# A change to a kernel

A Trainium2 kernel in raw Bass. Each change is traced through the code before it is run; then its result is given, and at the end why.

## The inputs

From the reference program:

~~~python
kernel_name = 'mk_xattn_ffn_d1_seqx_r4_c2f571'
~~~

The reference program's inputs, by name, type and shape:

~~~text
x: float32 [8, 512, 512]
ctx_2048: float32 [8, 64, 512]
itok_Sx4_0_63: int32 [512, 4]
L0_xattn_desc_router: float32 [64, 512]
L0_xattn_W_q: float32 [512, 512]
L0_xattn_b_q: float32 [512]
L0_ffn_Wg: float32 [8, 512]
L0_ffn_W1: float32 [1792, 512]
L0_ffn_W2: float32 [512, 1792]
L0_ffn_W3: float32 [1792, 512]
L0_ffn_A1: float32 [8, 32, 512]
L0_ffn_B1: float32 [8, 1792, 32]
L0_ffn_A2: float32 [8, 32, 1792]
L0_ffn_B2: float32 [8, 512, 32]
L0_ffn_A3: float32 [8, 32, 512]
L0_ffn_B3: float32 [8, 1792, 32]
~~~

## The kernel

This version passes the check below. Parts that the changes do not touch are left out, as marked.

~~~python
import concourse.bass as bass
from concourse import mybir
from contextlib import ExitStack
P = 128
B, S, H, F = 8, 512, 512, 1792
N, TOK = 64, 4
E, R = 8, 32
ER = E * R
KC = H // P
TT = S // P
FC = F // P
PAIRS = FC // 2
# ... lines 13 to 21 left out
NCLASS = 8
# ... lines 23 to 34 left out
UPB, DNB, LORA = 2 * KC * P, H, 2 * 2 * P
# ... lines 36 to 57 left out
def dn_loads_at(b, n):
    return len(HALVES) * ((b - 1) * PAIRS + n)
def a_loads_at(b):
    return len(HALVES) * (b - FIRST_FINE + 1)
def b2_loads_at(b):
    return len(HALVES) * (b - FIRST_FINE + 1)
def masks_at(b):
    return 4 * b
def gs_at(b):
    return sum(1 if fine(x) else 2 for x in range(b))
def a_tiles(b):
    return 0 if b == B else 2 if fine(b) else 4
def pair_tiles(b):
    return len(parts(b)) + TT
DP_AT = [4]
for _b in range(B):
    DP_AT.append(DP_AT[-1] + PAIRS * pair_tiles(_b) + a_tiles(_b + 1))
def dp_pair(b, g):
    return DP_AT[b] + g * pair_tiles(b) + (a_tiles(b + 1) if g == PAIRS - 1 else 0)
def dp_o(b, g, i):
    return dp_pair(b, g) + len(parts(b)) + i
def dp_a(b, t):
    return t if b == 0 else dp_pair(b - 1, PAIRS - 1) - a_tiles(b) + t
def dp_a_last(b):
    return dp_a(b, a_tiles(b) - 1)
DP_LATE = dp_a(1, 0)
def dp_bank(k):
    if 4 <= k < DP_LATE:
        return k % 2
    return k % 3 if k < 4 else (k - DP_LATE) % 3
DP_FREE_AT = [max([q + 1 for q in range(k) if dp_bank(q) == dp_bank(k)], default=0) for k in range(DP_AT[-1])]
W_FIRST = 10
def stands(c, u):
    return c >= 2 if u >= 3 else 1 <= c < FC - 1
def made_in(c, u):
    return c + 1 if u < 3 else c
def soon(b, c):
    return b == 0 and c % 2 == 1 and stands(c, 3)
W_ORDER = [(c, u) for c in range(2) for u in range(5)]
W_ORDER += [(made_in(c, u), u) for c in range(FC) for u in range(5) if stands(c, u)]
W_AT = {x: n for n, x in enumerate(W_ORDER)}
W_PIECES = len(W_ORDER)
def w_piece(c, u):
    return W_AT[made_in(c, u), u]
def w_up_ready(c):
    return W_AT[c, 2] + 1
def w_dn_ready(c):
    return W_AT[c, 4] + 1
W_FREE = {}
for _c in range(FC):
    for _u in range(5):
        if stands(_c, _u):
            _same = [w_piece(c, u) for c in range(FC) for u in range(5)
                     if stands(c, u) and (u == 4) == (_u == 4) and w_piece(c, u) < w_piece(_c, _u)]
            W_FREE[_c, _u] = max(_same) + 1 if _same else 0
W_WIDTH = (H, H, LORA, H, ER)
def down_in(b, c):
    last = FC - 4 if late(b) else FC - 2
    return c // 2 - 1 if c % 2 == 0 and 2 <= c <= last else None
def late(b):
    return b > 0
def begun(b):
    return 1 <= b < B
# ... lines 121 to 126 stand in the diff
GROUP_IN = {hi: g for g, (lo, hi) in enumerate(GROUPS[:-1])}
PAD = 8
def group_of(g):
    lo, hi = GROUPS[g]
    return lo * TT, (hi - lo) * TT
def squares_a_at(b):
    return TT * (b + 1) if b < 2 else 2 * TT * b
def squares_b_at(b):
    return 2 * TT * (b + 2) - 2 if b < B - 2 else TT * (B + b + 1)
def masked_units(b):
    if fine(b):
        return [(s, m, s, 0) for s in range(2) for m in range(2)]
    if pure(b):
        return [(2 * m + 1, m, s, 0) for m in range(2) for s in range(2)]
    return [(t, t // 2, s, t % 2) for t in range(4) for s in range(2)]
def stack(m):
    return [slice(x * P // 2, (x + 1) * P // 2) for x in (m, 1 - m)]
UNIT_AT = [0]
for _b in range(B):
    UNIT_AT.append(UNIT_AT[-1] + len(masked_units(_b)))
def last_of_tile(units, n):
    return n + 1 == len(units) or units[n + 1][0] != units[n][0]
def frees_tile(b, n):
    return b < MIXED and last_of_tile(masked_units(b), n)
def lows_at(b, n):
    return sum(not frees_tile(x, i) for x in range(b + 1) for i in range(n + 1 if x == b else len(masked_units(x))))
def build(nc, io, out):
    def dram(name, shape, dt=f32):
        return nc.dram_tensor(name, shape, dt, kind="Internal").ap()
    upb_scr, upl_scr = dram("upb_scr", (FC, P, 2 * UPB)), dram("upl_scr", (FC, 2 * WIN, 2 * 2 * P))
    dnb_scr, dnl_scr = dram("dnb_scr", (FC, P, 2 * DNB)), dram("dnl_scr", (FC, 2, P, 2 * P))
    dnw_scr = dram("dnw_scr", (FC, 2 * PITCH, P, 2, 2 * R))
    a_scr, b2_scr = dram("a_scr", (2 * PITCH, P, 2 * KC, 2, 2 * R)), dram("b2_scr", (2 * WIN, 2 * H))
    cls_scr, x1_scr = dram("cls_scr", (NCLASS * AREA, TABLE)), dram("x1_scr", (AREA, H))
    hot_scr, rw_scr = dram("hot_scr", (B, C_RW, S), bf16), dram("rw_scr", (B, 2, S))
    with ExitStack() as ctx:
        def sb(name, shape, dt=f32, at=ctx):
            return at.enter_context(nc.sbuf_tensor(name, shape, dt))
        def pair(name, shape, dt=f32):
            return [sb(f"{name}{j}", shape, dt) for j in range(2)]
        def sem(name):
            return ctx.enter_context(nc.semaphore(name))
        def bank(name):
            return ctx.enter_context(nc.psum_tensor(name, [P, 512], f32))
        ident = sb("ident", [P, P])
        A_sel = sb("A_sel", [P, 2, 2, KC, 2, P], f32r)
        B2_sel = sb("B2_sel", [P, 2, 2, H], f32r)
        upb, upl = [sb("upb0", [P, 2, 2, H], f32r)], [sb("upl0", [P, 2, 2, 2, P], f32r)]
        acc, tab = [sb("acc0", [P, TT, H])], pair("tab", [P, TT, TABLE])
        xn, xs = pair("xn", [P, H]), sb("xs", [P, KC, S])
        sel_t, hot_t = sb("sel_t", [TABLE, S]), sb("hot_t", [TABLE, S], bf16)
        spread = sb("spread", [2 * E, 4, P], bf16)
        idx, ids = sb("idx", [P, B * TT], u32), [sb(f"ids{j}", [P, TT], u32) for j in range(2)]
        picks = sb("picks", [P, 2 * (PURE + FINE)], i32)
        tsel = picks[:, 0:2 * PURE].rearrange("p (s j) -> p s j", s=2)
        window = picks[:, 2 * PURE:2 * (PURE + FINE)].rearrange("p (s j) -> p s j", s=2)
        natural = ExitStack()
        up_nat = sb("up_nat", [P, UPB + LORA], at=natural)
        dn_nat = sb("dn_nat", [P, DNB + ER], at=natural)
        with ExitStack() as early:
            def fr(name, shape, dt=f32):
                return sb(name, shape, dt, early)
            desc_nat, wg_nat, bq_nat = fr("desc_nat", [N, H]), fr("wg_nat", [E, H]), fr("bq_nat", [KC, P])
# ... lines 190 to 221 left out
            sw, gden, gw = fr("sw", [P, B * TT, 1]), fr("gden", [P, MOST, 1]), fr("gw", [P, MOST, 2])
            dw = fr("dw", [P, MOST, 1])
            c3 = [fr(f"c3_{g}", [P, PAD + group_of(g)[1], NCLASS]) for g in range(len(GROUPS))]
            pf = [fr(f"pf{x}", [P, PAD + TT, NCLASS]) for x in range(2)]
            m2 = fr("m2", [P, B * TT + 1, NCLASS])
            rank, pos = fr("rank", [P, MOST, NCLASS]), fr("pos", [P, MOST])
            pos_u = fr("pos_u", [P, B * TT], u32)
            cnt, over8, over3 = fr("cnt", [P, NCLASS]), fr("over8", [P, NCLASS, FINE]), fr("over3", [P, WIDE, PURE])
            full8, full3 = fr("full8", [P, NCLASS]), fr("full3", [P, WIDE])
            part = fr("part", [P, NCLASS, NCLASS])
            sum8, sum3, before8 = fr("sum8", [P, NCLASS + 1]), fr("sum3", [P, WIDE + 1]), fr("before8", [P, NCLASS + 1])
            took8, took3 = fr("took8", [P, NCLASS]), fr("took3", [P, WIDE])
            left8, left3, base8 = fr("left8", [P, NCLASS]), fr("left3", [P, WIDE]), fr("base8", [P, NCLASS])
            end3, pure8 = fr("end3", [P, WIDE]), fr("pure8", [P, NCLASS])
            lens, rows8, step = fr("lens", [P, NCLASS]), fr("rows8", [P, NCLASS]), fr("step", [P, NCLASS, NCLASS])
            ends, jump, jumps = fr("ends", [P, NCLASS + 1]), fr("jump", [P, NCLASS + 1]), fr("jumps", [P, NCLASS])
            past, moved = fr("past", [P, FINE_TILES, NCLASS]), fr("moved", [P, FINE_TILES])
            odd = fr("odd", [P, FINE, NCLASS - 1])
            iota_set, iota_exp, iota_cls = fr("iota_set", [P, N]), fr("iota_exp", [P, E]), fr("iota_cls", [P, NCLASS])
            area_at = fr("area_at", [P, NCLASS])
            tri, ones = fr("tri", [P, P]), fr("ones", [P, P])
            at_tile, sub_no = fr("at_tile", [P, FINE_TILES]), fr("sub_no", [P, FINE])
            lim, lim_e = fr("lim", [P, FINE]), fr("lim_e", [P, 3])
            upto, hops = fr("upto", [P, NCLASS, NCLASS]), fr("hops", [P, 2, NCLASS - 1])
        natural.close()
        upm, dnm = pair("upm", [P, 2, 2, 2, P], f32r), pair("dnm", [P, 2, 2, P], f32r)
        def up_tile(j, u, s):
            return (upm if u else upl)[j][:, s, :, :, :]
        def dn_base(b, g, j):
            if ending(b, g):
                return A_sel[:, 0, j, :, :, :].rearrange("p k s c -> p (k s c)").rearrange("p (s c) -> p s c", s=2)
            return dnb[j][:, :, :]
        def s_words(b, c):
            j = c % 2
            if ending(b, c // 2):
                return am_hi[:, 0, j, 1, :], am_lo[:, 0, j, 1, :]
            return s_hi[j][:, :], s_lo[j][:, :]
        def dn_tile(j, u, s):
            return (dnm if u else dnl)[j][:, s, :, :]
        upb.append(sb("upb1", [P, 2, 2, H], f32r))
        upl.append(sb("upl1", [P, 2, 2, 2, P], f32r))
        dnb, dnl = pair("dnb", [P, 2, DNB], f32r), pair("dnl", [P, 2, 2, P], f32r)
        xt_hi, xt_lo = sb("xt_hi", [P, KC, S], f32r), sb("xt_lo", [P, KC, S], f32r)
        am_hi, am_lo = sb("am_hi", [P, 2, 2, 2, S], f32r), sb("am_lo", [P, 2, 2, 2, S], f32r)
        mask = pair("mask", [P, 2, 2, S], bf16)
        rw = sb("rw", [P, 2, S])
        gate0, gate1 = pair("gate0_", [P, S]), pair("gate1_", [P, S])
        p_hi, p_lo = pair("p_hi", [P, S], f32r), pair("p_lo", [P, S], f32r)
        q_hi, q_lo = pair("q_hi", [P, S], f32r), pair("q_lo", [P, S], f32r)
        s_hi, s_lo = pair("s_hi", [P, S], f32r), pair("s_lo", [P, S], f32r)
        s_raw = sb("s_raw", [P, S])
        acc.append(sb("acc1", [P, TT, H]))
        g_acc = sb("g_acc", [P, 2, 2, S])
        def a_nat(m, a):
            return row[3][:, m * 2 + a, :]
        def up_from(c):
            return row[0][:, :, :].rearrange("p i c -> p (i c)")[:, 0:UPB + LORA] if c == 1 else up_nat
        def dn_from(c):
            return row[1][:, :, :].rearrange("p i c -> p (i c)")[:, 0:DNB + ER] if c == 1 else dn_nat
        def b2_nat(k):
            return row[4][:, :, :].rearrange("p i c -> p (i c)")[:, k * ER:(k + 1) * ER]
        xA, xA2, xB, xB2 = bank("xA"), bank("xA2"), bank("xB"), bank("xB2")
        dp = [bank(f"dp{i}") for i in range(3)]
        fb = bank("fb")
# ... lines 286 to 291 stand in the diff
        consts, desc_in, wq_in, tok_in = sem("consts"), sem("desc_in"), sem("wq_in"), sem("tok_in")
        a_in, b2_in, wg_in, ctx_in_s = sem("a_in"), sem("b2_in"), sem("wg_in"), sem("ctx_loaded")
        x_in = [sem(f"x_in{r}") for r in range(RING)]
        desc_ready, desc_done = sem("desc_ready"), sem("desc_done")
        sw_ready, sw_done, sum_ready, sum_done = sem("sw_ready"), sem("sw_done"), sem("sum_ready"), sem("sum_done")
        ctx_ready, ctx_done, cw_ready, cw_done = sem("ctx_ready"), sem("ctx_done"), sem("cw_ready"), sem("cw_done")
        order, order_z = sem("order"), sem("order_z")
        sq, ln_done = sem("sq"), sem("ln_done")
        ve_a, ve_b, rs_a_s, rs_b_s = sem("ve_a"), sem("ve_b"), sem("rs_a_done"), sem("rs_b_done")
        bias_used, rank_read = sem("bias_used"), sem("rank_read")
        rows_ready, rows_done = sem("rows_ready"), sem("rows_done")
        sct_ready, sct_done, tok_ready, tok_done = sem("sct_ready"), sem("sct_done"), sem("tok_ready"), sem("tok_done")
        gap_a, gap_b, eg_a_s, eg_b_s = sem("gap_a"), sem("gap_b"), sem("eg_a_done"), sem("eg_b_done")
        wd_done, wdt_ready, wdt_done = sem("wd_done"), sem("wdt_ready"), sem("wdt_done")
        mix_ready, x1_done, cwg_ready, cwg_done = sem("mix_ready"), sem("x1_done"), sem("cwg_ready"), sem("cwg_done")
        m2_done, rank_ready, pos_done, scat = sem("m2_done"), sem("rank_ready"), sem("pos_done"), sem("scat")
        cnt_ready, idx_done = sem("cnt_ready"), sem("idx_done")
        small_t, small_hi, small_lo = sem("small_t"), sem("small_hi"), sem("small_lo")
        up_nat_in, dn_nat_in, up_one_in, dn_one_in = sem("up_nat_in"), sem("dn_nat_in"), sem("up_one_in"), sem("dn_one_in")
        wt_ready, whi, wlo = sem("wt_ready"), sem("whi"), sem("wlo")
        ab_out = sem("ab_out")
        up_out = [sem(f"up_out{j}") for j in range(2)]
        dn_out = [sem(f"dn_out{j}") for j in range(2)]
        w1_in, w3_in = [sem(f"w1_in{j}") for j in range(2)], [sem(f"w3_in{j}") for j in range(2)]
        upl_in = [sem(f"upl_in{j}") for j in range(2)]
        dn_in = [sem(f"dn_in{j}") for j in range(2)]
        as_in, bs_in = sem("as_in"), sem("bs_in")
        tab_first, got_first = [sem(f"tab_first{i}") for i in range(TT)], [sem(f"got_first{i}") for i in range(TT)]
        ids_first = sem("ids_first")
        got, tab_in, ids_done, xr_done = sem("got"), sem("tab_in"), sem("ids_done"), sem("xr_done")
        xst_ready, xst_done = sem("xst_ready"), sem("xst_done")
        selt_ready, selt_done = sem("selt_ready"), sem("selt_done")
        x1_out, cls_zero = sem("x1_out"), sem("cls_zero")
        spread_made, mask_made, mask_taken = sem("spread_made"), sem("mask_made"), sem("mask_taken")
        plan_consts, eix_done, class_step = sem("plan_consts"), sem("eix_done"), sem("class_step")
        hot_out, rw_out, mask_in, rw_in = sem("hot_out"), sem("rw_out"), sem("mask_in"), sem("rw_in")
        xt_hi_done, xt_ready = sem("xt_hi_done"), sem("xt_ready")
        dp_ready, dp_free = sem("dp_ready"), sem("dp_free")
        am_raw, amh, am_low = sem("am_raw"), sem("amh"), sem("am_low")
        am_two, am_zero = sem("am_two"), sem("am_zero")
        x1base, x3base, seed1, seed3 = sem("x1base"), sem("x3base"), sem("seed1"), sem("seed3")
        x1a, x1b, x3a, x3b = sem("x1a"), sem("x1b"), sem("x3a"), sem("x3b")
        silu0, silu1 = sem("silu0"), sem("silu1")
        gate, p_done, q_done, s_done = sem("gate"), sem("p_done"), sem("q_done"), sem("s_done")
        ph, qh, sh, sl = sem("ph"), sem("qh"), sem("sh"), sem("sl")
        g_prod, g_done, gh, gl = sem("g_prod"), sem("g_done"), sem("gh"), sem("gl")
        y_out = sem("y_out")
        block = ctx.enter_context(nc.Block())
        xr = io["x"].rearrange("b (i p) h -> b p i h", p=P)
        out_rows = out.rearrange("b s h -> (b s) h")
        @block.sync
        def _(sp):
            def load_x(b):
                r = b % RING
                if b >= RING:
                    sp.wait_ge(x1_out, 16 * (b - RING + 1))
                    sp.wait_ge(sq, squares_b_at(b - RING))
                for i in range(TT):
                    sp.dma_start(row[r][:, i, :], xr[b, :, i, :]).then_inc(x_in[r], 16)
            def load_small():
                sp.wait_ge(x1_out, 16 * RING)
                sp.wait_ge(sq, squares_b_at(RING - 1))
                for m, name in enumerate(("A1", "A3")):
# ... lines 355 to 512 left out
            for b in range(1, B):
                load_dn(b, 0)
                for c in range(FC):
                    if c + 2 < FC:
                        load_up(b, c + 2)
                    elif b < B - 1:
# ... lines 519 to 531 left out
        def _(pool):
# ... lines 533 to 669 left out
            pool.memset(ident[:, :], 0.0).then_inc(consts, 1)
            pool.memset(ones[:, :], 1.0).then_inc(consts, 1)
            pool.wait_ge(consts, 2)
            pool.affine_select(out=ident[:, :], in_=ident[:, :], compare_op=ALU.not_equal, fill=1.0,
# ... lines 674 to 688 left out
            pool.memset(tbl[:, :, C_ID + 1:TABLE], 0.0).then_inc(consts, 1)
            pool.memset(m2[:, 0, :], 0.0).then_inc(consts, 1)
            for t in c3 + pf + pf_p:
                pool.memset(t[:, 0:PAD, :], 0.0).then_inc(consts, 1)
            pool.iota(lim_e[:, :], pattern=[[2, 3]], base=2, channel_multiplier=0,
                      allow_small_or_imprecise_dtypes=True).then_inc(plan_consts, 1)
            pool.iota(lim[:, :], pattern=[[SUB, FINE]], base=SUB, channel_multiplier=0,
                      allow_small_or_imprecise_dtypes=True).then_inc(plan_consts, 1)
            for t in (sum8, sum3, before8, ends, jump):
                pool.memset(t[:, 0:1], 0.0).then_inc(plan_consts, 1)
            pool.memset(upto[:, :, :], 1.0).then_inc(plan_consts, 1)
            pool.wait_ge(plan_consts, 8)
            pool.affine_select(out=upto[:, :, :], in_=upto[:, :, :], compare_op=ALU.is_ge, fill=0.0, base=0,
                               pattern=[[1, NCLASS], [-1, NCLASS]], channel_multiplier=0).then_inc(plan_consts, 1)
            for s in range(2):
                for k in range(NCLASS - 1):
                    pool.memset(hops[:, s, k:k + 1], float(SLOT_WIN[s][k + 1] - SLOT_WIN[s][k])).then_inc(plan_consts, 1)
            pool.memset(spread[:, :, :], 1.0).then_inc(spread_made, 1)
            pool.wait_ge(spread_made, 1)
            pool.affine_select(out=spread[:, :, :], in_=spread[:, :, :], compare_op=ALU.is_ge, fill=0.0,
                               base=0, pattern=[[P, 4], [1, P]], channel_multiplier=-R).then_inc(spread_made, 1)
            pool.wait_ge(spread_made, 2)
            pool.affine_select(out=spread[:, :, :], in_=spread[:, :, :], compare_op=ALU.is_ge, fill=0.0,
                               base=R - 1, pattern=[[-P, 4], [-1, P]], channel_multiplier=R).then_inc(spread_made, 1)
            pool.wait_ge(consts, 16 + len(c3 + pf + pf_p))
            pool.wait_ge(plan_consts, 9 + 2 * (NCLASS - 1))
            classes(0)
            scatter_rows(0, range(10))
            classes(1)
            scatter_rows(0, range(10, 4 * TT))
            for g in range(1, len(GROUPS)):
                scatter_rows(g, range(group_of(g)[1]))
            pool.wait_ge(scat, 16 * TT * B)
            pool.wait_ge(idx_done, 1)
            gather_tables(0)
            gather_rows(0)
            store_table(0)
            load_rw(0)
            for b in range(B):
                if b < B - 1:
                    if b + 1 in (MIXED, FIRST_FINE):
                        pool.wait_ge(idx_done, 4 if fine(b + 1) else 2)
                    gather_tables(b + 1)
                    gather_rows(b + 1)
                    store_table(b + 1)
                    load_masks(b + 1)
                    load_rw(b + 1)
                    if b + 1 == FIRST_FINE:
                        pool.wait_ge(x3b, FC * (b + 1))
                        pool.memset(am_lo[P // 2:P, :, :, 0, :].bitcast(f32), 0.0).then_inc(am_zero, 1)
                scatter_out(b)
            pool.wait_ge(y_out, 16 * TT * B)
        @block.tensor
        def _(pe):
            def product(dst, operands, start):
                passes = []
                for x in operands:
                    if len(x) == 4:
                        lh, ll, rh, rl = x
                        passes += [(lh, rh), (lh, rl), (ll, rh)]
                    else:
                        passes += [x]
                for y, (lhs, rhs) in enumerate(passes):
# ... lines 752 to 757 stand in the diff
                    if b == 1:
                        pe.wait_ge(ctx_done, i + 1)
                    elif b >= 2:
                        pe.wait_ge(x1_done, TT * (b - 2) + (i + 1))
                    for k in range(KC):
                        mm = pe.transpose(pt[i][:, k * P:(k + 1) * P], row[b % RING][:, i, k * P:(k + 1) * P],
                                          ident[:, :])
                    mm.then_inc(rows_ready, 1)
            def scores(b):
                for x in range(2):
                    pe.wait_ge(rows_done, TT * b + 2 * (x + 1))
                    if b:
                        pe.wait_ge(sct_done, b)
                    c = slice(x * 2 * P, (x + 1) * 2 * P)
                    for k in range(KC):
# ... lines 773 to 778 stand in the diff
                for i in range(TT):
                    mm = pe.transpose(p_tok[:, i * P:(i + 1) * P], sc_t[:, i * P:(i + 1) * P], ident[:, :])
                mm.then_inc(tok_ready, 1)
            def weights_front(b):
                pe.wait_ge(wd_done, b + 1)
                if b:
                    pe.wait_ge(wdt_done, b)
                for i in range(TT):
# ... lines 787 to 792 stand in the diff
                for i in range(TT):
                    pe.matmul(pt[i][:, :], wd_t[:, i * P:(i + 1) * P], ctx_in[:, b // 2, :], start=True, stop=True)\
                      .then_inc(mix_ready, 1)
            def turn_context():
                pe.wait_ge(ctx_in_s, 32)
                pe.wait_ge(rows_done, TT)
                for k in range(KC):
                    for c in range(B // 2):
                        mm = pe.transpose(pt[k][:, c * P:(c + 1) * P], ctx_in[:, c, k * P:(k + 1) * P], ident[:, :])
                    mm.then_inc(ctx_ready, 1)
            def context_products():
                for c in range(B // 2):
                    for k in range(KC):
                        mm = pe.matmul(p_misc[:, c * EX:(c + 1) * EX], ctx_t[:, k, c * P:(c + 1) * P],
                                       w_score[:, k, N:WS], start=(k == 0), stop=(k == KC - 1))
                mm.then_inc(cw_ready, 1)
            def mixture_logits(b):
                pe.wait_ge(cw_done, 1)
                if b:
                    pe.wait_ge(cwg_done, b)
                groups = sum(1 for t in GROUP_IN if t < b)
                if groups:
                    pe.wait_ge(rank_read, groups)
                for i in range(TT):
                    mm = pe.matmul(p_misc[:, i * EX:(i + 1) * EX], wd_t[:, i * P:(i + 1) * P],
                                   cw[:, b // 2 * EX:(b // 2 + 1) * EX], start=True, stop=True)
                mm.then_inc(cwg_ready, 1)
            def ranks(g):
                first, n = group_of(g)
                pe.wait_ge(m2_done, g + 1)
                if g < 2:
                    pe.wait_ge(cwg_done, GROUPS[g][1] + 1)
                elif g == 2:
                    pe.wait_ge(sct_done, B)
                else:
                    pe.wait_ge(tok_done, B)
                dst = rank_bank[g][:, P:P + n * NCLASS]
                pe.matmul(dst, tri[:, :], c3[g][:, PAD:PAD + n, :], start=True, stop=False)
                pe.matmul(dst, ones[:, :], m2[:, first:first + n, :], start=False, stop=True).then_inc(rank_ready, 1)
            pe.wait_ge(consts, 3)
            pe.wait_ge(desc_in, 32)
            for k in range(KC):
                pe.transpose(p_misc[:, k * N:(k + 1) * N], desc_nat[:, k * P:(k + 1) * P], ident[0:N, 0:N])
            pe.transpose(p_misc[:, KC * N:KC * N + KC], bq_nat[:, :], ident[0:KC, 0:KC])
            pe.wait_ge(wg_in, 16)
            for k in range(KC):
                mm = pe.transpose(p_misc[:, 384 + k * E:384 + (k + 1) * E], wg_nat[:, k * P:(k + 1) * P],
                                  ident[0:E, 0:E])
            mm.then_inc(desc_ready, 1)
            pe.wait_ge(desc_done, 1)
            pe.wait_ge(wq_in, 16)
            for d in range(KC):
                for k in range(KC):
                    pe.matmul(p_sc[:, d * N:(d + 1) * N], wq_nat[:, k, d * P:(d + 1) * P], desc_t[:, k, :],
                              start=(k == 0), stop=(k == KC - 1))
            for k in range(KC):
                mm = pe.matmul(p_tok[:, 0:N], bq_wide[:, k, :], desc_t[:, k, :], start=(k == 0), stop=(k == KC - 1))
            mm.then_inc(sw_ready, 1)
            rows_front(0)
            pe.wait_ge(sw_done, 1)
            for k in range(KC):
                mm = pe.matmul(p_wd[:, 0:N + E], ones[:, :], w_score[:, k, 0:N + E], start=(k == 0),
                               stop=(k == KC - 1))
            mm.then_inc(sum_ready, 1)
            pe.wait_ge(sum_done, 1)
            scores(0)
            turn_context()
            pe.wait_ge(bias_used, 1)
            scores_back(0)
            for b in range(B):
                if b < B - 1:
# ... lines 864 to 871 stand in the diff
                    context_products()
                mixture_logits(b)
            ranks(2)
            pe.wait_ge(a_in, 32)
            pe.wait_ge(x1_done, TT * B)
            for u in range(4):
                for k in range(KC):
                    mm = pe.transpose(small_bank[u][:, k * P:(k + 1) * P], a_nat(u % 2, u // 2)[:, k * P:(k + 1) * P],
                                      ident[:, :])
                mm.then_inc(small_t, 1)
            ranks(3)
            pe.wait_ge(wdt_done, B)
            pe.matmul(p_wd[:, 0:NCLASS], ones[:, :], m2[:, B * TT, :], start=True, stop=True)\
              .then_inc(cnt_ready, 1)
            pe.wait_ge(b2_in, 64)
            for x in range(2):
                pe.wait_ge(rank_read, 3 + x)
                for k in range(KC):
                    mm = pe.transpose(small_bank[4 + x][:, k * P:(k + 1) * P], b2_nat(k)[:, x * P:(x + 1) * P],
                                      ident[:, :])
                mm.then_inc(small_t, 1)
            def piece(c, u, dst):
                if u == 2:
                    cols = [2 * H + m * ER + t * P for t in range(2) for m in range(2)]
                else:
                    at = H if u in (1, 4) else 0
                    cols = [at + q * P for q in range(W_WIDTH[u] // P)]
                src = up_from(c) if u < 3 else dn_from(c)
                for n, q in enumerate(cols):
                    mm = pe.transpose(dst[:, n * P:(n + 1) * P], src[:, q:q + P], ident[:, :])
                mm.then_inc(wt_ready, 1)
            for n, (c, u) in enumerate(W_ORDER[:W_FIRST]):
                if c == 1:
# ... lines 905 to 910 stand in the diff
                    pe.wait_ge(wlo, n - 3)
                piece(c, u, small_bank[n % 4])
            def weights_at(b, c, u):
                if b or not stands(c, u):
                    return
                if u == 4 and 6 <= c <= 9:
                    pe.wait_ge(xst_done, TT + c - 5)
                elif u == 4 and c in (2, 10):
                    pe.wait_ge(selt_done, 4 if c == 10 else 2)
                if W_FREE[c, u]:
                    pe.wait_ge(wlo, W_FREE[c, u])
                elif u == 0:
                    pe.wait_ge(dp_free, 3)
                if u < 3:
                    pe.wait_ge(up_nat_in, 64 * (c + 1))
                else:
                    pe.wait_ge(dn_nat_in, 32 * c)
                piece(made_in(c, u), u, w_bank(u))
            def turn_rows(b, i, dst):
                pe.wait_ge(xr_done, TT * b + (i + 1))
                for k in range(KC):
                    mm = pe.transpose(dst[:, k * P:(k + 1) * P], xn[i % 2][:, k * P:(k + 1) * P], ident[:, :])
                mm.then_inc(xst_ready, 1)
            def turn_table(b):
                if b:
                    pe.wait_ge(tab_in, 16 * TT * b)
                for i in range(TT):
                    if b == 0:
                        pe.wait_ge(tab_first[i], 16)
                    mm = pe.transpose(fb[0:TABLE, i * P:(i + 1) * P], tab[b % 2][:, i, :], ident[:, :])
                mm.then_inc(selt_ready, 1)
            def base(j, m):
                return [(upb[j][:, m, 0, k * P:(k + 1) * P], upb[j][:, m, 1, k * P:(k + 1) * P],
                         xt_hi[:, k, :], xt_lo[:, k, :]) for k in range(KC)]
            def lora(b, j, m, s, dst):
                if b < MIXED:
                    return product(dst[:, :], [(upl[j][:, t, 0, m, :], upl[j][:, t, 1, m, :], am_hi[:, m, s, t, :],
                                                am_lo[:, m, s, t, :]) for t in range(2)], False)
                for u in range(2):
                    w, c = up_tile(j, u, s), half(u)
                    if fine(b):
                        ops = [(w[:, 0, m, :], x[:, m, s, 0, c]) for x in (am_hi, am_lo)]
                    else:
                        ops = [(w[:, 0, m, :], w[:, 1, m, :], am_hi[:, m, s, 0, c], am_lo[:, m, s, 0, c])]
                    mm = product(dst[:, c], ops, False)
                return mm
            def dp_tile(k):
                if DP_FREE_AT[k]:
                    pe.wait_ge(dp_free, DP_FREE_AT[k])
                if k == DP_LATE + 2:
                    pe.wait_ge(wlo, w_piece(FC - 1, 3) + 1)
                return dp[dp_bank(k)]
            def a_tile(b, t):
                dst = dp_tile(dp_a(b, t))
                if fine(b):
                    pe.wait_ge(as_in, 16 * a_loads_at(b))
                    for u in range(2):
                        for k in range(KC):
                            if t == 0 and u == 0:
                                pe.wait_ge(xt_ready, b * KC + (k + 1))
                            mm = product(dst[:, half(u)], [(A_sel[:, u, t, k, 0, :], A_sel[:, u, t, k, 1, :],
                                                            xt_hi[:, k, half(u)], xt_lo[:, k, half(u)])], k == 0)
                    mm.then_inc(dp_ready, 1)
                    return
                m, x = t // 2, t % 2
                for k in range(KC):
                    if t == 0:
                        pe.wait_ge(xt_ready, b * KC + (k + 1) if b else TT)
                    mm = product(dst[:, :], [(A_sel[:, x, m, k, 0, :], A_sel[:, x, m, k, 1, :], xt_hi[:, k, :],
# ... lines 980 to 988 left out
            def down_g(b, g):
                k = dp_pair(b, g)
                for s, t in parts(b):
                    hi, lo = (q_hi, q_lo) if s else (p_hi, p_lo)
                    dst = dp_tile(k)
                    if b < MIXED:
                        mm = product(dst[:, :], [(dnl[j][:, t, 0, :], dnl[j][:, t, 1, :], hi[j][:, :], lo[j][:, :])
                                                 for j in range(2)], True)
                    else:
                        for u in range(2):
# ... lines 999 to 1004 left out
                            mm = product(dst[:, c], ops, True)
                    mm.then_inc(dp_ready, 1)
                    k += 1
            def down_o(b, g, i):
                dst = dp_tile(dp_o(b, g, i))
# ... lines 1010 to 1014 left out
                return product(dst[:, :], ops, True)
            def finish_o(b, i):
                c = slice(i * P, (i + 1) * P)
                dst = dp[dp_bank(dp_o(b, PAIRS - 1, i))]
                words = [(0, i // 2)] if fine(b) else [(t, t) for t in range(2)]
                product(dst[:, :], [(p_hi[x][:, c], p_lo[x][:, c], B2_sel[:, t, 0, :], B2_sel[:, t, 1, :])
# ... lines 1021 to 1028 left out
            def prepare_next(b, c):
                if b == B:
                    return
                if 6 <= c <= 9:
# ... lines 1033 to 1036 left out
                    if b == 1:
                        pe.wait_ge(wlo, w_dn_ready(c - 1))
                    turn_rows(b, i, fb)
                elif c == 10:
                    pe.wait_ge(xst_done, TT * b + TT)
                    if b == 1:
                        pe.wait_ge(wlo, w_dn_ready(c - 1))
                    turn_table(b)
            def x1_base(b, c):
                n, j = b * FC + c, c % 2
                if b:
                    pe.wait_ge(w1_in[j], 16 * ((b - 1) * PAIRS + c // 2 + 1))
                else:
                    pe.wait_ge(wlo, w_up_ready(c))
                if n:
                    pe.wait_ge(silu0, n)
                product(xA[:, :], base(j, 0), True).then_inc(x1base, 1)
            def chunk(b, c):
                n, j = b * FC + c, c % 2
                loads = (b - 1) * PAIRS + c // 2 + 1
                if c or not begun(b):
                    x1_base(b, c)
                weights_at(b, c, 0)
                if b:
                    pe.wait_ge(w3_in[j], 16 * loads)
                if n:
                    pe.wait_ge(p_done, n)
                product(xB[:, :], base(j, 1), True).then_inc(x3base, 1)
                weights_at(b, c, 1)
                if c == FC - 1 and late(b):
                    down_inputs(b, PAIRS - 2)
                    down_g(b, PAIRS - 2)
                    if b < B - 1:
                        down_os(b, PAIRS - 2)
                if c == 0 and b < MIXED:
                    pe.wait_ge(dp_free, dp_a_last(b) + 1)
                elif c == 0:
                    pe.wait_ge(am_low, lows_at(b, len(masked_units(b)) - 1))
                    if fine(b):
                        pe.wait_ge(am_two, 4 * (b - FIRST_FINE + 1))
                        pe.wait_ge(am_zero, 1)
                if b:
                    pe.wait_ge(upl_in[j], 16 * up_loads_at(b, c // 2 + 1))
                pe.wait_ge(seed1, n + 1)
                lora(b, j, 0, 0, xA).then_inc(x1a, 1)
                lora(b, j, 0, 1, xA2).then_inc(x1b, 1)
                weights_at(b, c, 2)
                prepare_next(b + 1, c)
                pe.wait_ge(seed3, n + 1)
                lora(b, j, 1, 0, xB).then_inc(x3a, 1)
                lora(b, j, 1, 1, xB2).then_inc(x3b, 1)
                if down_in(b, c) is not None:
                    down(b, down_in(b, c))
                elif (b, c) == (B - 1, FC - 1):
                    down_os(b, PAIRS - 2)
                weights_at(b, c, 3)
                weights_at(b, c, 4)
            turn_table(0)
            pe.wait_ge(spread_made, 3)
            pe.wait_ge(selt_done, 1)
            pe.wait_ge(wlo, W_FIRST)
            pe.wait_ge(small_lo, 6)
            for x in range(4):
# ... lines 1100 to 1108 stand in the diff
            for b in range(B):
                for c in range(FC):
                    chunk(b, c)
                if b < B - 1:
                    for t in range(a_tiles(b + 1)):
                        a_tile(b + 1, t)
                if begun(b + 1):
                    x1_base(b + 1, 0)
                down_inputs(b, PAIRS - 1)
                down_g(b, PAIRS - 1)
                for i in range(3):
                    down_o(b, PAIRS - 1, i)
                pe.wait_ge(gl, gs_at(b + 1))
                if fine(b):
                    pe.wait_ge(bs_in, 16 * b2_loads_at(b))
                for i in range(3):
                    finish_o(b, i)
                down_o(b, PAIRS - 1, 3)
                finish_o(b, 3)
        @block.scalar
        def _(act):
            squared, logs = [0], [0]
            def squares(src, out):
                n = squared[0]
                if n >= 4:
                    act.wait_ge(sq, n - 3)
                act.activation(junk[n % 4][:, :], src, ACT.Square, accum_out=out).then_inc(sq, 1)
                squared[0] += 1
            def squares_a(b, some):
                act.wait_ge(x_in[b % RING], 64 * (b // RING + 1))
                for i in some:
                    squares(row[b % RING][:, i, :], ssq_a[:, b, i:i + 1])
            def squares_b(b):
                for i in range(TT):
                    act.wait_ge(x1_done, TT * b + (i + 1))
                    squares(row[b % RING][:, i, :], ssq_b[:, b, i:i + 1])
            def inverse_root(b, v, ln, rs, ready, done):
                act.wait_ge(ready, b + 1)
                act.activation(ln[:, b, :], v[:, b, :], ACT.Ln).then_inc(ln_done, 1)
                logs[0] += 1
                act.wait_ge(ln_done, logs[0])
                act.activation(rs, ln[:, b, :], ACT.Exp, scale=-0.5).then_inc(done, 1)
            def take_rows(b, some):
                if b:
                    act.wait_ge(sct_ready, b)
                for i in some:
                    act.wait_ge(rows_ready, TT * b + (i + 1))
                    act.activation(xs_f[:, :, i * P:(i + 1) * P], pt[i][:, :].rearrange("p (k t) -> p k t", k=KC),
                                   ACT.Copy).then_inc(rows_done, 1)
            def take_scores(b):
                act.wait_ge(sct_ready, b + 1)
                if b:
                    act.wait_ge(tok_ready, b)
                act.activation(sc_t[:, :], p_sc[:, :], ACT.Copy).then_inc(sct_done, 1)
            def expo(b, gp, eg, ready, done, scale):
                act.wait_ge(ready, b + 1)
                act.activation(eg[:, b, :], gp[:, b, :], ACT.Exp, scale=scale).then_inc(done, 1)
            def take_weights(b):
                act.wait_ge(wdt_ready, b + 1)
                if b:
                    act.wait_ge(cwg_ready, b)
                act.activation(wd_t[:, :], p_wd[:, :], ACT.Copy).then_inc(wdt_done, 1)
            act.dma_start(desc_nat[:, :], io["desc"]).then_inc(desc_in, 16)
# ... lines 1172 to 1215 left out
            def piece_hi(n, c, u, src):
# ... lines 1217 to 1220 left out
                if u < 2:
                    dst, s = upb[j][:, u, 0, :], src[:, 0:H]
                elif u == 2:
                    dst = upl[j][:, :, 0, :, :]
                    s = src[:, :].rearrange("p (t m c) -> p t m c", t=2, m=2)
                elif u == 3:
                    dst, s = dnb[j][:, 0, :], src[:, 0:DNB]
                else:
                    dst, s = dnl[j][:, :, 0, :], src[:, 0:ER].rearrange("p (t c) -> p t c", t=2)
                act.activation(dst, s, ACT.Copy).then_inc(whi, 1)
# ... lines 1231 to 1233 left out
            def normal_row(b, i):
                if b == 0:
                    act.wait_ge(got_first[i], 16)
                elif i == 0:
# ... lines 1238 to 1253 left out
            def take_table(b):
# ... lines 1255 to 1260 left out
                act.activation(hot_t[:, :], fb[0:TABLE, :], ACT.Copy).then_inc(selt_done, 1)
                act.activation(sel_t[:, :], fb[0:TABLE, :], ACT.Copy).then_inc(selt_done, 1)
# ... lines 1263 to 1294 left out
            def prepare_next(b, c):
# ... lines 1296 to 1300 left out
                elif 6 <= c <= 9:
                    take_turned(b, c - 6, fb)
                    if c <= 7:
                        normal_row(b, c - 4)
                elif c == 10:
                    take_table(b)
            def chunk(b, c):
# ... lines 1308 to 1311 left out
                act.activation(xA2[:, :], xA[:, :], ACT.Copy).then_inc(seed1, 1)
# ... lines 1313 to 1326 left out
                act.activation(gate0[j][:, :], xA[:, :], ACT.Silu).then_inc(silu0, 1)
# ... lines 1328 to 1357 left out
        def _(v):
# ... lines 1359 to 1519 left out
            def running(src, n, dst, limit=None):
                t = part[:, 0:n, 0:n]
                link(v.tensor_tensor(t, wide(src.unsqueeze(1), [P, n, n]), upto[:, 0:n, 0:n], ALU.mult))
                link(v.tensor_reduce(dst[:, 1:n + 1], t, axis=AXIS.X, op=ALU.add))
                if limit is not None:
                    link(v.tensor_scalar(dst[:, 1:n + 1], dst[:, 1:n + 1], float(limit), None, ALU.min))
# ... lines 1526 to 1538 left out
            def plan():
                v.wait_ge(cnt_ready, 1)
                link(v.tensor_copy(cnt[:, :], p_wd[:, 0:NCLASS]))
# ... lines 1542 to 1599 left out
            v.tensor_copy(w_score[:, :, 0:N], p_sc[:, 0:KC * N].rearrange("p (k n) -> p k n", k=KC))\
# ... lines 1601 to 1604 left out
            v.scalar_tensor_tensor(w_score[:, :, 0:N + E], wide(p_wd[:, 0:N + E].unsqueeze(1), [P, KC, N + E]), -1.0 / H,
# ... lines 1606 to 1643 left out
            def piece_lo(n, c, u, src):
# ... lines 1645 to 1649 left out
                elif u == 2:
                    h, lo = upl[j][:, :, 0, :, :], upl[j][:, :, 1, :, :]
                    s = src[:, :].rearrange("p (t m c) -> p t m c", t=2, m=2)
                elif u == 3:
# ... lines 1654 to 1680 left out
            def masked(b):
# ... lines 1682 to 1693 left out
                for n, (t, m, s, x) in enumerate(units):
# ... lines 1695 to 1704 left out
                    elif n >= 2:
# ... lines 1706 to 1803 left out
            for x in range(4):
                v.wait_ge(mask_made, x + 1)
                v.tensor_copy(mask[0][:, x // 2, x % 2, :], small_bank[x][:, :]).then_inc(mask_taken, 1)
# ... lines 1807 to 1811 left out
            v.wait_ge(mask_taken, 4)
# ... lines 1813 to 1867 left out
~~~

## The check

Each version is built for the chip and then run in the instruction-level simulator with its race detector on. The run must end, and the outputs must be finite and agree with the reference within bounds. A version can fail by a data race, a semaphore race, a deadlock, NaN or inf, wrong values, a read of memory that it has not written, or a refusal by the build. The simulator fills memory that was never written with NaN and refuses most reads of bytes that still belong to an earlier tile. The race detector takes semaphore waits and drains, with what follows from them, as order. Queue order serves between TensorE's matmuls and transposes, except in the row-tile case below; on another engine it does not order a compute instruction's write after an earlier compute instruction's read, whatever the distance. It also counts as data races, when nothing orders them, two engines on one PSUM bank and 32-partition quadrant, reads included; two matmuls from different row tiles of one tiling mode into one bank and quadrant; and two Pool instructions in which different Q7 cores both read or both write the same 16 partitions, the cores being counted from each operand's start partition. A wait on an engine's compute instruction covers its earlier compute instructions. Most reads of SBUF or PSUM bytes last written under another tensor's name are refused, padding included.

## Change 1, to the kernel above

~~~diff
--- before.py
+++ after.py
@@ -121,6 +121,7 @@
 def ending(b, g):
     return b == B - 1 and g == PAIRS - 1
 EX = E + 1
+WARM = 120
 WS = N + EX
 GROUPS = ((0, 4), (4, 6), (6, 7), (7, 8))
 POOLED = 2
@@ -286,6 +287,8 @@
         pt, p_sc, p_tok, p_wd, p_misc = (xA, xA2, xB, xB2), dp[0], dp[1], dp[2], fb
         small_bank = (xA, xA2, xB, xB2, p_sc, p_tok)
         rank_bank = (p_misc, p_misc, p_sc, p_tok)
+        warm_weights, warm_scores = p_wd[:, 0:WARM], p_sc[:, 0:WARM]
+        warm_pieces, warm_rows = fb[:, 0:WARM], xA[:, 0:WARM]
         def w_bank(u):
             return fb if u == 4 else dp[2]
         turn_bank = (dp[0], dp[1], dp[2], dp[0])
@@ -752,6 +755,9 @@
                     mm = pe.matmul(dst, lhs, rhs, start=start and y == 0, stop=y == len(passes) - 1,
                                    skip_group_check=True)
                 return mm
+            def keep_warm(n, dst):
+                for _ in range(n):
+                    pe.matmul(dst, ident[:, :], ident[:, 0:WARM], start=True, stop=True)
             def rows_front(b):
                 pe.wait_ge(x_in[b % RING], 64 * (b // RING + 1))
                 for i in range(TT):
@@ -773,6 +779,7 @@
                         mm = pe.matmul(p_sc[:, c], w_score[:, k, :], xs_f[:, k, c], start=(k == 0), stop=(k == KC - 1))
                 mm.then_inc(sct_ready, 1)
             def scores_back(b):
+                keep_warm(2, warm_weights)
                 pe.wait_ge(sct_done, b + 1)
                 if b:
                     pe.wait_ge(tok_done, b)
@@ -787,6 +794,7 @@
                     mm = pe.transpose(p_wd[:, i * P:(i + 1) * P], wd[b % 2][:, i, :], ident[:, :])
                 mm.then_inc(wdt_ready, 1)
             def mixture(b):
+                keep_warm(2, warm_scores)
                 pe.wait_ge(wdt_done, b + 1)
                 if b < B - 1:
                     pe.wait_ge(rows_done, TT * (b + 1) + TT)
@@ -864,8 +872,12 @@
                     rows_front(b + 1)
                     scores(b + 1)
                     scores_back(b + 1)
+                if b == B - 1:
+                    keep_warm(12, warm_scores)
                 if b - 1 in GROUP_IN:
                     ranks(GROUP_IN[b - 1])
+                if b == B - 1:
+                    keep_warm(4, warm_scores)
                 weights_front(b)
                 mixture(b)
                 if b == 0:
@@ -905,6 +917,10 @@
                     pe.wait_ge(up_one_in if u < 3 else dn_one_in, 64 if u < 3 else 32)
                 else:
                     pe.wait_ge(up_nat_in if u < 3 else dn_nat_in, 64 if u < 3 else 32)
+                if n == 0:
+                    keep_warm(16, warm_pieces)
+                elif n >= 4:
+                    keep_warm(1, warm_pieces)
                 if n < 4:
                     pe.wait_ge(small_lo, 1 + n)
                 else:
@@ -1100,9 +1116,15 @@
                 pe.matmul(small_bank[x][:, :], spread[:, x, :], hot_t[0:2 * E, :], start=True, stop=True)\
                   .then_inc(mask_made, 1)
             for i in range(TT):
+                if i == 0:
+                    pe.wait_ge(mask_taken, 1)
+                    keep_warm(5, warm_rows)
+                else:
+                    keep_warm(3, warm_rows)
                 if i == 3:
                     pe.wait_ge(xt_ready, 1)
                 turn_rows(0, i, turn_bank[i])
+            keep_warm(5, warm_rows)
             for t in range(4):
                 a_tile(0, t)
             pe.wait_ge(mask_taken, 4)
~~~

### Trace

1. Hunks in order.
 - `WARM = 120` is a constant.
 - Views: `warm_weights` = p_wd (dp[2]), `warm_scores` = p_sc (dp[0]), `warm_pieces` = fb, `warm_rows` = xA, each columns 0:120.
 - `keep_warm` issues n fp32 matmuls, ident by ident[:, 0:120], with no increment.
 - `scores_back` gets 2 into p_wd before its waits.
 - `mixture` gets 2 into p_sc before its waits.
 - b = 7 gets 12 and 4 into p_sc around the ranks.
 - The piece loop gets 16 at n = 0 and 1 for each n >= 4, into fb.
 - Startup gets a wait on mask_taken 1, then 5 + 3 + 3 + 3 + 5 into xA.

2. Legality. `ident` is `sb("ident", [P, P])`, fp32, entered on ctx, so it outlives the early stack. TensorE's first line is `pe.wait_ge(consts, 3)`, the wait the existing transposes from ident rely on. Output is 128 x 120 fp32, 480 bytes of a 2 KiB bank. Contraction is the full 128 rows. Start and stop are both true, so each is a closed group. The Trainium skill's PSUM page says such a first matmul clears the written bits of the whole bank, so an open group in that bank would be harmed. This must be checked at each place, together with readers on ScalarE and VectorE.

3. `scores_back(0)`, p_wd. Earlier contents: the `ones` by w_score sums in columns 0:72, closed by stop at k = 3. Could VectorE still read them? The reader is `v.scalar_tensor_tensor(w_score[:, :, 0:N + E], wide(p_wd[:, 0:N + E]...`, one instruction over all 72 columns. TensorE passed `pe.wait_ge(sum_done, 1)`, and also bias_used 1. The increment of sum_done is on a line left out, but `scores(0)` reads the w_score written there after the same wait. Closed for the printed reader.

4. `scores_back(b+1)`, p_wd, in iteration b.
 - b = 0: nothing was written to p_wd since the sums except the warm matmuls.
 - b = 3: the last contents are from weights_front(2), read by `act.activation(wd_t[:, :], p_wd[:, :], ACT.Copy).then_inc(wdt_done, 1)`. mixture(2) in iteration 2 did `pe.wait_ge(wdt_done, 3)`, so the read has ended.
 - b = 6: mixture(5) waited for 6, the copy for batch 5. Closed.
 Could the warm data be taken for weights? weights_front(b) comes later on TensorE and transposes four blocks of 128 columns, covering all 512, before wdt_ready. The skill states that matmuls complete in program order. Nothing warms p_wd between weights_front and its copy, since mixture's warm target is p_sc. Closed.

5. `mixture(b)`, p_sc. In iteration b, scores(b+1) filled p_sc in halves; the reader is `act.activation(sc_t[:, :], p_sc[:, :], ACT.Copy).then_inc(sct_done, 1)`. Then scores_back(b+1) runs `pe.wait_ge(sct_done, b + 2)`, ahead of mixture(b).
 - b = 0: sct_done 2 was passed.
 - b = 4: 6 was passed.
 - b = 7: no scores(8); 8 was passed in iteration 6.
 The matmuls of scores(b+2) come after mixture(b) and start each half afresh, and no warm call stands between the two halves. The earlier desc products in p_sc were read before sw_done, which was waited on. Closed.

6. b = 7 extra calls. With the printed GROUPS, GROUP_IN is {4: 0, 6: 1, 7: 2}. b - 1 = 6 gives ranks(1), whose bank is p_misc, so neither the 12 nor the 4 in p_sc disturb its two-matmul group. Is any rank already standing in p_sc? ranks(2) is the only user and is issued after the loop, in columns 128:160. mixture(7)'s two precede it as well. No later warm call targets p_sc, so its rank remains for VectorE. Closed.

7. The piece loop, fb, which is p_misc. Earlier contents: mixture logits of batch 7, and ranks 0 and 1 in columns from 128. At n = 0 TensorE has passed `pe.wait_ge(rank_read, 3 + x)` for x = 1, so rank_read 4. With one increment per group this means all four rank reads. Is the batch 7 logits read also finished? mixture_logits(7) itself waits only for cwg_done 7, so the direct wait is missing. However ranks(3) waited for m2_done 4, for group (7, 8), the routing of batch 7, which is computed from those very logits; rank_read 4 then follows on VectorE. The exact VectorE lines are left out, but data order puts the read first.
 During n = 0..9, pieces go to `small_bank[n % 4]`, that is xA, xA2, xB, xB2, never fb. n = 4 and n = 9 each add one matmul to fb with no reader. `turn_table(0)` later writes fb on TensorE before selt_ready, then no warm call uses fb. Closed.

8. Startup, xA. The four mask products write small_bank[0..3]; VectorE does `v.tensor_copy(mask[0][...], small_bank[x][:, :]).then_inc(mask_taken, 1)` in x order. The new `pe.wait_ge(mask_taken, 1)` is met by x = 0, the copy of xA itself; later copies read the other three banks. The mask product used K = 16 rows and the warm one 128, but the wait separates them. All five calls follow it. xA's older piece readers were covered by `pe.wait_ge(wlo, W_FIRST)`, already required for the mask writes. turn_bank is dp[0], dp[1], dp[2], dp[0]; a_tile also uses dp. x1_base(0, 0) next writes xA with start true, after these on the same queue, and the ScalarE seed copy waits behind it. Closed.

9. Could the added wait hang? TensorE has issued mask_made 1 to 4 before it, and VectorE's copy 0 waits for mask_made 1. A cycle requires VectorE to need a turned row before that copy. Lines 1706 to 1803 are left out; nothing printed shows it. The printed turning order on TensorE has masks first, and normal_row is on ScalarE. Warm matmuls themselves raise no semaphore, so no count shifts. No printed line makes a cycle.

10. Weighing. The riskiest access is the fb write at n = 0 against the last logits read, closed by rank_read 4 behind m2_done 4; next is the new mask_taken wait, whose prior VectorE lines are unseen. Every other bank is idle by a wait TensorE has already passed, and no warm result is read. The forecast is that the version ends with the same outputs and passes.

Verdict before the run: it passes the check (chance of passing: 87 in 100).

### Result

The version passed the check. It also gave the right result on a Trainium2 chip.

## Why change 1 passed

A near version failed with a data race:

~~~text
PsumBankConflict: PSUM bank conflict (core 0): DVE READ(fb) and the earlier PE WRITE(fb) both use PSUM bank 7, partitions 0-31, and nothing orders them: the earlier instruction is PE instruction #353 and engine DVE is only synchronized with PE instructions through #347.
Prior Instruction I-7168 :  PE Matmult out=[dt.float32@fb_set+264:[[512, 128], [1, 120]]] in=[dt.float32@ident_set:[[128, 128], [1, 120]], dt.float32@ident_set:[[128, 128], [1, 128]]] start_tensor_calc=True stop_tensor_calc=True tile_size=(128, 128) tile_position=(0, 0) 
[cut]
~~~

From that version to this one:

~~~diff
--- before.py
+++ after.py
@@ -288,5 +288,6 @@
         small_bank = (xA, xA2, xB, xB2, p_sc, p_tok)
         rank_bank = (p_misc, p_misc, p_sc, p_tok)
-        warm_loop, warm_rows = fb[:, 512 - P - WARM:512 - P], xA[:, 0:WARM]
+        warm_weights, warm_scores = p_wd[:, 0:WARM], p_sc[:, 0:WARM]
+        warm_pieces, warm_rows = fb[:, 0:WARM], xA[:, 0:WARM]
         def w_bank(u):
             return fb if u == 4 else dp[2]
@@ -779,5 +780,5 @@
                 mm.then_inc(sct_ready, 1)
             def scores_back(b):
-                keep_warm(2, warm_loop)
+                keep_warm(2, warm_weights)
                 pe.wait_ge(sct_done, b + 1)
                 if b:
@@ -794,5 +795,5 @@
                 mm.then_inc(wdt_ready, 1)
             def mixture(b):
-                keep_warm(2, warm_loop)
+                keep_warm(2, warm_scores)
                 pe.wait_ge(wdt_done, b + 1)
                 if b < B - 1:
@@ -873,9 +874,9 @@
                     scores_back(b + 1)
                 if b == B - 1:
-                    keep_warm(12, warm_loop)
+                    keep_warm(12, warm_scores)
                 if b - 1 in GROUP_IN:
                     ranks(GROUP_IN[b - 1])
                 if b == B - 1:
-                    keep_warm(4, warm_loop)
+                    keep_warm(4, warm_scores)
                 weights_front(b)
                 mixture(b)
@@ -918,7 +919,7 @@
                     pe.wait_ge(up_nat_in if u < 3 else dn_nat_in, 64 if u < 3 else 32)
                 if n == 0:
-                    keep_warm(16, warm_loop)
+                    keep_warm(16, warm_pieces)
                 elif n >= 4:
-                    keep_warm(1, warm_loop)
+                    keep_warm(1, warm_pieces)
                 if n < 4:
                     pe.wait_ge(small_lo, 1 + n)
~~~

The easiest place to break was a warm matmul landing in a bank that another engine is still reading. The check counts bank and quadrant, so disjoint columns do not help.

The near version put every loop warm call in `fb`, columns 264:384. `fb` is also `p_misc`, where `ranks(0)` leaves 128:256 for VectorE. Counting the printed matmuls and transposes from 1, #347 is the second matmul of `ranks(0)` at b = 5, and #353 is the second warm matmul of `mixture(5)`. So the DVE read is likely the rank read; the message does not name its instruction. The wait `pe.wait_ge(rank_read, groups)` stands only in `mixture_logits`, after that warm call.

Here `keep_warm(2, warm_scores)` writes `p_sc` instead. Its reader, the `sc_t` copy, is finished because `scores_back(b + 1)` has passed `pe.wait_ge(sct_done, b + 1)`, that is sct_done b + 2 in iteration b. `p_wd` is covered by `wdt_done` in the previous `mixture`, and before the first `mixture` by `sum_done`. The pieces may keep `fb`, since `pe.wait_ge(rank_read, 3 + x)` has reached 4. `xA` has the new `mask_taken` wait.

The trace in hindsight. The forecast was right. Steps 5 and 7 decide it: step 5 covers `p_sc` with sct_done 2, 6 and 8 at b = 0, 4 and 7, and step 7 covers `fb` with rank_read 4 behind m2_done 4. Steps 3, 7 and 9 rested partly on lines left out: the sum_done increment, the VectorE routing, and the VectorE code before the mask copies. The pass settles for this check that the new `mask_taken` wait makes no cycle and that the last logits read is ordered before the `fb` writes.

To carry over. When dummy matmuls are added to keep TensorE busy, check for each call that TensorE has already waited for the last reader of the whole target bank; free columns in a bank still being read do not suffice.
